# A change to a kernel

A Trainium2 kernel in raw Bass. Each change is traced through the code before it is run; then its result is given, and at the end why.

## The inputs

From the reference program:

~~~python
kernel_name = 'mk_gnn_resnorm_d2_gnn_r8_6b7390'
~~~

The reference program's inputs, by name, type and shape:

~~~text
x: float32 [1250, 512]
src: int32 [21250]
dst: int32 [21250]
edge_weight: float32 [21250]
node_vec1: float32 [1250, 1]
L0_gnn_f_w1: float32 [64, 16]
L0_gnn_f_b1: float32 [16]
L0_gnn_f_w2: float32 [16, 16]
L0_gnn_f_b2: float32 [16]
L0_gnn_s1_w: float32 [4, 16, 512]
L0_gnn_s1_b: float32 [4, 512]
L0_gnn_b1_w: float32 [4, 16, 512]
L0_gnn_b1_b: float32 [4, 512]
L0_gnn_wq: float32 [4, 512, 512]
L0_gnn_bq: float32 [4, 512]
L0_gnn_wk: float32 [4, 512, 512]
L0_gnn_bk: float32 [4, 512]
L0_gnn_wv: float32 [4, 512, 512]
L0_gnn_bv: float32 [4, 512]
L0_gnn_wo: float32 [4, 512, 512]
L0_gnn_bo: float32 [4, 512]
L0_gnn_s2_w: float32 [4, 16, 512]
L0_gnn_s2_b: float32 [4, 512]
L0_gnn_b2_w: float32 [4, 16, 512]
L0_gnn_b2_b: float32 [4, 512]
L0_gnn_m_w1: float32 [4, 512, 512]
L0_gnn_m_b1: float32 [4, 512]
L0_gnn_m_w2: float32 [4, 512, 512]
L0_gnn_m_b2: float32 [4, 512]
L1_gnn_weight: float32 [512, 512]
~~~

## The kernel

This version passes the check below. Parts that the changes do not touch are left out, as marked.

~~~python
from contextlib import ExitStack
import concourse.bass as bass
from concourse import mybir
ALU = mybir.AluOpType
ACT = mybir.ActivationFunctionType
AX = mybir.AxisListType
F32 = mybir.dt.float32
F32R = mybir.dt.float32r
BF16 = mybir.dt.bfloat16
F16 = mybir.dt.float16
I32 = mybir.dt.int32
P = 128
N = 1250
NT = -(-N // P)
NP = NT * P
LAST = N - (NT - 1) * P
D = 512
KT = D // P
H = 4
DH = D // H
LAYERS = 4
C16 = 16
FREQS = 32
EPS = 1e-5
SCALE = float(DH) ** -0.5
ABSENT = -1e30
E = 21250
GK = 3
GE = GK * P
NG = -(-E // GE)
# ... lines 31 to 34 left out
AHEAD = SBUFS - 1
UNROLL_G = 2 * CHUNK_G
ET = NG * GK
FULL_G = E // GE
TAIL_E = E - FULL_G * GE
GROUPS = NT // 2
# ... lines 41 to 46 stand in the diff
BIG = 3.0e38
COND_PART = (0, 0, 0, 1, 1, 2)
WEIGHT_PART = (0, 1, 2, 0, 1, 0)
START = NT
CW_TAIL = 2 * NT * N - (4 * NP + 2 * KT * NP + 4 * NP)
# ... lines 52 to 55 left out
WT_ROUNDS = ((0, 4), (4, 8), (8, NT))
# ... lines 57 to 65 left out
assert H * NT % LBUFS == 0
QKO = KT
MLP1 = QKO + 3 * H
MLP2 = MLP1 + KT
JOBS = ("v0", "v1", "qk0", "v2", "v3", "qk1", "v4", "v5", "qk2", "v6", "v7", "qk3", "v8", "qk4", "v9")
PER = dict(
    cond_ready=2 * NT, stats_ready=2 * NT, rstd_ready=2 * NT, y_ready=2 * NT, y_turned=2 * NT,
# ... lines 73 to 82 stand in the diff
    bias_cur=1,
)
def build(nc, T, out):
    ctx = ExitStack()
    with ctx:
        def sb(name, shape, dt, c=ctx):
            return c.enter_context(nc.sbuf_tensor(name, shape, dt))
        def sem(name):
            return ctx.enter_context(nc.semaphore(name))
        w_dram = nc.dram_tensor("w_table", [NT, P, N], F32).ap()
        l_dram = nc.dram_tensor("l_table", [NT, P, N], F32).ap()
        w_stack = nc.dram_tensor("w_stack", [SLOTS, C16, CKINDS, LAYERS, D], BF16).ap()
# ... lines 95 to 101 stand in the diff
        bn = sb("bn", [P, 2, 6], F32)
        mv = sb("mv", [P, 2 * NT, 2], F32)
        rs = sb("rs", [P, 2 * NT], F32)
        tiny = sb("tiny", [P, 1], F32)
# ... lines 106 to 112 stand in the diff
        fcol = sb("fcol", [64, 3], F32)
        fcol_i = sb("fcol_i", [64, 1], I32)
        oT_hi = sb("oT_hi", [P, PAIR], F32R)
        oT_lo = sb("oT_lo", [P, PAIR], F32R)
        with ExitStack() as prep:
            row_raw = sb("row_raw", [KINDS + CKINDS * C16, LAYERS * D], F32, prep)
            row_part = [sb(f"row_part{i}", [KINDS + CKINDS * C16, LAYERS * D], BF16, prep) for i in range(2)]
        with ExitStack() as fin:
            lw_hi = sb("lw_hi", [P, KT, D], F32R, fin)
            lw_lo = sb("lw_lo", [P, KT, D], F32R, fin)
        piece = sb("piece", [P, 2, D], F32)
        wqk_hi = sb("wqk_hi", [P, 2, KT, DH], F32R)
        wqk_lo = sb("wqk_lo", [P, 2, KT, DH], F32R)
        wo_hi = sb("wo_hi", [P, D], F32R)
        wo_lo = sb("wo_lo", [P, D], F32R)
        with ExitStack() as prep:
            with ExitStack() as late:
                cpart = [sb(f"cpart{i}", [C16, NP], BF16, late) for i in range(3)]
# ... lines 131 to 137 left out
        with ExitStack() as tables:
            CW = sb("CW", [P, 2, NT, N], F32, tables)
# ... lines 140 to 185 left out
        with ExitStack() as fin:
            z_hi = sb("z_hi", [P, NT, D], F32R, fin)
            z_lo = sb("z_lo", [P, NT, D], F32R, fin)
        v_hi = sb("v_hi", [P, NT, D], F32R)
        v_lo = sb("v_lo", [P, NT, D], F32R)
        with ExitStack() as start_of_layer:
            wv_hi = sb("wv_hi", [P, KT, D], F32R, start_of_layer)
            wv_lo = sb("wv_lo", [P, KT, D], F32R, start_of_layer)
        with ExitStack() as fin:
            lw_raw = sb("lw_raw", [P, KT, D], F32, fin)
# ... lines 196 to 200 left out
        with ExitStack() as start_of_layer:
            y1 = sb("y1", [P, 3, D], F32, start_of_layer)
        prob = sb("prob", [P, 3, NP], F32)
        ps = ctx.enter_context(nc.psum_tensor("ps", [P, 8 * 512], F32))
        def bank(b, lo=0, hi=512):
# ... lines 206 to 212 stand in the diff
        cond_raw, cond_hi, cond_parts, cstack_in, iota_set = (sem(n) for n in ("cond_raw", "cond_hi", "cond_parts", "cstack_in", "iota_set"))
        table_zero, edges_ready, edges_turned, eplan = (sem(n) for n in ("table_zero", "edges_ready", "edges_turned", "eplan"))
        flag_read = sem("flag_read")
        a_dist, a_onehot = sem("a_dist"), sem("a_onehot")
        e_win, e_parts, e_onehot, e_sum, e_added, e_chain = (sem(n) for n in ("e_win", "e_parts", "e_onehot", "e_sum", "e_added", "e_chain"))
        g_chain, g_onehot, g_sum, g_added = (sem(n) for n in ("g_chain", "g_onehot", "g_sum", "g_added"))
        tables_done, w_stored, mask_in, mask_ln, mask_done = (sem(n) for n in ("tables_done", "w_stored", "mask_in", "mask_ln", "mask_done"))
        x0_in = sem("x0_in")
        l_stored = sem("l_stored")
        l_in = [sem(f"l_in{i}") for i in range(LBUFS)]
        lw_in, lw_turned, lw_hi_done, lw_split = (sem(n) for n in ("lw_in", "lw_turned", "lw_hi_done", "lw_split"))
        fchain, fstats, frstd, x1_ready, x1_turned, x1_hi, x1_split = (sem(n) for n in ("fchain", "fstats", "frstd", "x1_ready", "x1_turned", "x1_hi", "x1_split"))
        fvar, x0_bn = sem("fvar"), sem("x0_bn")
        pool_passed, dve_passed, act_passed = sem("pool_passed"), sem("dve_passed"), sem("act_passed")
        z_ready, z_hi_done, z_split, pad_zero = (sem(n) for n in ("z_ready", "z_hi_done", "z_split", "pad_zero"))
        wt_in = [sem(f"wt_in{i}") for i in range(3)]
        wt_turned, wt_hi_done, wt_split, agg_ready, agg_added, res_ready = (sem(n) for n in ("wt_turned", "wt_hi_done", "wt_split", "agg_ready", "agg_added", "res_ready"))
        stored = [sem(f"stored{i}") for i in range(2)]
# ... lines 231 to 237 left out
        def nt(t):
            return slice(t * P, (t + 1) * P)
# ... lines 240 to 257 left out
        def piece_parts(n):
            raw = piece[:, n % 2, :]
            if n < QKO:
                return raw, wv_hi[:, n, :], wv_lo[:, n, :]
            if n >= MLP1:
                which, t = divmod(n - MLP1, KT)
                return raw, mw_hi[which][:, t, :], mw_lo[which][:, t, :]
            what = (n - QKO) % 3
            if what == 2:
                return raw, wo_hi[:], wo_lo[:]
            return raw.rearrange("p (t n) -> p t n", t=KT), wqk_hi[:, what], wqk_lo[:, what]
# ... lines 269 to 274 left out
        def _(sp):
            for s in counted:
                sp.sem_inc(s, START)
            sp.wait_ge(pre_set, 1)
            sp.dma_start(sin_a[:, 0:N], T["node_vec1"].rearrange("n o -> o n").broadcast_to([64, N])).then_inc(noise_in, 16)
            sp.dma_start(f_w1[:], T["L0_gnn_f_w1"]).then_inc(f_in, 16)
            sp.dma_start(f_b1[:, 0:1], T["L0_gnn_f_b1"].rearrange("(c o) -> c o", o=1)).then_inc(f_in, 16)
            sp.wait_ge(pre_set, 2)
            sp.dma_start(f_w2[0:C16, :], T["L0_gnn_f_w2"]).then_inc(f_in, 16)
            sp.dma_start(f_w2[32:33, :], T["L0_gnn_f_b2"].rearrange("(o c) -> o c", o=1)).then_inc(f_in, 16)
            sp.wait_ge(pre_set, 4)
            rows = FULL_G * GE
            for dst, src in ((src_i[:], T["src"]), (dst_i[:], T["dst"]), (ef[:, 3, :], T["edge_weight"])):
                sp.dma_start(dst[0:FULL_G, :], src[0:rows].rearrange("(g e) -> g e", e=GE)).then_inc(edge_in, 16)
                sp.dma_start(dst[FULL_G:NG, 0:TAIL_E], src[rows:E].rearrange("(o e) -> o e", o=1)).then_inc(edge_in, 16)
            sp.dma_start(dst_i[FULL_G:NG, TAIL_E:GE],
                         T["dst"][E - (GE - TAIL_E):E].rearrange("(o e) -> o e", o=1)).then_inc(edge_in, 16)
            for i, name in enumerate(("L0_gnn_bq", "L0_gnn_bk", "L0_gnn_m_b1")):
                rows = slice(i * LAYERS * KT, (i + 1) * LAYERS * KT)
                sp.dma_start(bias_rows[rows, :], T[name].rearrange("l (t p) -> (l t) p", p=P)).then_inc(bias_in, 16)
            for k, name in enumerate(("s1_b", "s2_b", "b1_b", "b2_b", "bv", "bo", "m_b2")):
                sp.dma_start(row_raw[k:k + 1, :], T["L0_gnn_" + name].rearrange("(o l) d -> o (l d)", o=1)).then_inc(rows_in, 16)
            for k, name in enumerate(("s1_w", "s2_w", "b1_w", "b2_w")):
                rows = slice(KINDS + k * C16, KINDS + (k + 1) * C16)
                sp.dma_start(row_raw[rows, :].rearrange("j (l d) -> j l d", l=LAYERS),
                             T["L0_gnn_" + name].rearrange("l j d -> j l d")).then_inc(rows_in, 16)
            sp.wait_ge(cond_parts, 1)
            for i, part in enumerate(COND_PART):
                sp.dma_start(cstack[i * C16:(i + 1) * C16, :], cpart[part][:]).then_inc(cstack_in, 16)
            sp.wait_ge(pre_set, 5)
            sp.wait_ge(cstack_in, 16 * SLOTS)
            sp.dma_start(x[:, 0:NT - 1, :], T["x"][0:(NT - 1) * P, :].rearrange("(t p) d -> p t d", p=P)).then_inc(x_in, 16)
            sp.dma_start(x[0:LAST, NT - 1, :], T["x"][(NT - 1) * P:N, :]).then_inc(x_in, 16)
            sp.wait_ge(row_parts, 3)
            for i, part in enumerate(WEIGHT_PART):
                for k in range(CKINDS):
                    sp.dma_start(w_stack[i, :, k].rearrange("j l d -> j (l d)"),
# ... lines 312 to 359 stand in the diff
            sp.dma_start(x0[:, 0:NT - 1, :], T["x"][0:(NT - 1) * P, :].rearrange("(t p) d -> p t d", p=P)).then_inc(x0_in, 16)
            sp.dma_start(x0[0:LAST, NT - 1, :], T["x"][(NT - 1) * P:N, :]).then_inc(x0_in, 16)
            sp.wait_ge(S["o_ready"], START + LAYERS * PER["o_ready"])
            sp.dma_start(lw_raw[:], T["L1_gnn_weight"].rearrange("(t p) d -> p t d", p=P)).then_inc(lw_in, 16)
            sp.wait_ge(pad_zero, 1)
            for j in range(NT):
                if j >= 3:
                    sp.wait_ge(wt_turned, 3 * (j - 2))
                sp.dma_start(prob[:, j % 3, 0:N], w_dram[j]).then_inc(wt_in[j % 3], 16)
# ... lines 369 to 375 left out
        def _(pool):
# ... lines 377 to 381 left out
            pool.wait_ge(iota_set, 3)
            pool.iota(iota_i[:], [[1, NP]], base=0, channel_multiplier=0).then_inc(iota_set, 1)
            pool.affine_select(out=ident[:], in_=ident[:], pattern=[[-1, P]], compare_op=ALU.not_equal,
# ... lines 385 to 391 stand in the diff
            for i in range(2):
                pool.wait_ge(row_parts, i + 1)
                pool.tensor_tensor(row_raw[:], row_raw[:], row_part[i][:], ALU.subtract).then_inc(rchain, 1)
# ... lines 395 to 400 left out
            with pool.If(flag < 1):
                with pool.Fori(0, NCH // 2) as i:
                    for c in range(2):
                        pool.wait_ge(e_win, i * 2 + c + 1)
                        pool.wait_ge(bias_in, 48)
                        for part in range(3):
                            oh = win[:, c, :, 0, :].rearrange("p (g b) w -> p g b w", b=GK)
                            o = win[:, c, :, 1 + part, :].rearrange("p (g b) w -> p g b w", b=GK)
                            wp = wpart[:, part, bass.ds(i * UNROLL_G + c * CHUNK_G, CHUNK_G), :]
                            m = pool.tensor_tensor(o, oh, wp.unsqueeze(3).to_broadcast([P, CHUNK_G, GK, WIN]), ALU.mult)
                        m.then_inc(e_parts, 1)
                pool.wait_ge(e_parts, NCH)
            for t in range(NT - 1):
                pool.wait_ge(S["stats_ready"], START + t + 1)
# ... lines 415 to 421 stand in the diff
                    pool.sem_inc(pool_passed, 1)
                def rsqrt(n):
                    i = n % (2 * NT)
                    wait("stats_ready", n + 1)
                    settled()
# ... lines 427 to 441 stand in the diff
                                       hT_hi[:, c % 2, 2 * half_:2 * half_ + 2, :].bitcast(F32), ALU.subtract)\
                        .then_inc(S["h_split"], 1)
# ... lines 444 to 473 stand in the diff
                rsqrt(2 * NT - 1)
                for c in range(GROUPS):
                    h_rest(c, 0)
                    h_rest(c, 1)
                    if c == 0:
# ... lines 479 to 487 stand in the diff
                i = n % 4
                pool.wait_ge(fstats, n + 1)
                pool.tensor_scalar(rs[:, i:i + 1], mv[:, i, 1:2], EPS, None, ALU.add).then_inc(fvar, 1)
# ... lines 491 to 493 left out
        def _(act):
# ... lines 495 to 498 left out
            act.activation(cpart32[:], ps[0:C16, 0:NP], ACT.Exp, bias=f_b1[:, 1:2], scale=-1.0).then_inc(hexp, 1)
            for i in range(3):
                act.wait_ge(rchain, i + 1)
                act.activation(row_part[i][:], row_raw[:], ACT.Copy).then_inc(row_parts, 1)
            act.wait_ge(cond_raw, 1)
            act.activation(cpart[0][:], ps[0:C16, 3 * 512:3 * 512 + NP], ACT.Copy).then_inc(cond_hi, 1)
            act.wait_ge(eplan, 2)
            flag = act.value_load(grow_i[0:1, NG:NG + 1], min_val=0, max_val=1)
            with act.If(flag < 1):
                def distance(group, j):
                    act.activation(dist[:, j % 2, :], iota_h[:], ACT.Abs, bias=eT[:, 0, GK - 1, group], scale=-1.0).then_inc(a_dist, 1)
                distance(slice(0, 1), 0)
                with act.Fori(0, NG // UNROLL_G) as i:
                    for j in range(UNROLL_G):
                        act.wait_ge(a_onehot, START + i * UNROLL_G + j)
                        act.sem_inc(act_passed, 1)
                        distance(bass.ds(i * UNROLL_G + j + 1, 1), j + 1)
                        act.wait_ge(a_dist, START + i * UNROLL_G + j + 1)
                        act.wait_ge(e_sum, START + i * UNROLL_G + j - AHEAD)
                        act.activation(onehot[:, j % SBUFS, GK - 1, :], dist[:, j % 2, :], ACT.Relu, bias=1.0, scale=-1.0)\
                           .then_inc(a_onehot, 1)
            for t in range(NT):
                if t == 0:
                    act.wait_ge(tables_done, 1)
                    act.wait_ge(flag_read, 1)
                    act.wait_ge(iota_set, 7)
# ... lines 525 to 533 stand in the diff
                    t = n % NT
                    wait("y_turned", n + 1)
                    act.activation(yT_hi[:, :, nt(t)], bank(5 + n % 2).rearrange("p (k c) -> p k c", k=KT),
                                   ACT.Copy).then_inc(S["y_hi"], 1)
                def qk_hi_(h, c):
                    wait("qk_ready", GROUPS * h + c + 1)
# ... lines 540 to 543 left out
                def v_hi_(t):
                    wait("v_ready", t + 1)
                    act.activation(v_hi[:, t, :], bank(job_bank(f"v{t}")), ACT.Copy).then_inc(S["v_hi"], 1)
                def exp(i):
                    wait("masked", i + 1)
                    buf = prob[:, i % 3, 0:N]
                    act.activation(buf, buf, ACT.Exp, bias=nmax[:, i % 4:i % 4 + 1], scale=-1.0,
                                   accum_out=rsum[:, i % 4:i % 4 + 1]).then_inc(S["exped"], 1)
                    wait("masked", i + 1)
                    act.dma_start(Lr[:, i % LBUFS, 0:N], l_dram[(i + LBUFS) % NT]).then_inc(l_in[i % LBUFS], 16)
                def pt_hi_(h, g, r):
                    n = (GROUPS * h + g) * 5 + r
                    wait("turned", n + 1)
                    if r == 0:
                        wait("o_ready", GROUPS * h + g)
                    o, i = round_view(PT_hi, n, r)
                    act.activation(o, i, ACT.Copy).then_inc(S["pt_hi"], 1)
                def o_hi_(h, g):
                    wait("o_ready", GROUPS * h + g + 1)
                    wait("wo_ready", NT * h + 2 * g)
                    act.activation(oT_hi[:], bank(7, 0, PAIR), ACT.Copy).then_inc(S["o_hi"], 1)
                def relu(c, half_):
# ... lines 566 to 570 left out
                        wait("m2_ready", 2 * (c - 1))
                    for i in range(2):
                        t = 2 * half_ + i
# ... lines 574 to 595 stand in the diff
                    if t == 1:
                        wait("bias_cur", 1)
                    if t:
# ... lines 599 to 605 left out
                for h in range(H):
                    for g in range(GROUPS):
                        last, more = g == GROUPS - 1, h < H - 1
# ... lines 609 to 612 left out
                        for r in range(5):
# ... lines 614 to 618 left out
                            for n in pieces(h, g, r):
                                piece_hi(n)
                    o_hi_(h, GROUPS - 1)
                    if h < H - 1:
# ... lines 623 to 626 left out
                for n in range(2):
                    piece_hi(MLP2 + n)
                for c in range(GROUPS):
# ... lines 630 to 632 left out
                    relu(c, 1)
                    if c < GROUPS - 1:
                        y_hi_(NT + 2 * c + 3)
# ... lines 636 to 641 stand in the diff
            for t in range(NT):
                act.wait_ge(x1_turned, t + 1)
                act.activation(yT_hi[:, :, nt(t)], bank(5 + t % 2).rearrange("p (k c) -> p k c", k=KT), ACT.Copy)\
                   .then_inc(x1_hi, 1)
                if t:
                    act.wait_ge(z_ready, t)
                    act.activation(z_hi[:, t - 1, :], bank(3 + (t - 1) % 2), ACT.Copy).then_inc(z_hi_done, 1)
            act.wait_ge(z_ready, NT)
            act.activation(z_hi[:, NT - 1, :], bank(3 + (NT - 1) % 2), ACT.Copy).then_inc(z_hi_done, 1)
            for j in range(NT):
                for r, (lo, hi) in enumerate(WT_ROUNDS):
# ... lines 653 to 656 left out
                    act.activation(WT_hi[:, j % 2, lo:hi, :], bank(5 + n % 2, 0, (hi - lo) * P).rearrange("p (k c) -> p k c", c=P),
                                   ACT.Copy).then_inc(wt_hi_done, 1)
        @block.vector
        def _(dve):
            dve.memset(sin_a[:, N:NP], 0.0).then_inc(pre_set, 1)
            dve.memset(f_w2[:], 0.0).then_inc(pre_set, 1)
            dve.memset(cstack[SLOTS * C16:STACK, :], 1.0).then_inc(dchain, 1)
# ... lines 664 to 694 left out
            dve.wait_ge(rows_in, 16 * (KINDS + CKINDS))
            dve.tensor_scalar(row_raw[0:2, :], row_raw[0:2, :], 1.0, None, ALU.add).then_inc(rchain, 1)
            dve.wait_ge(f_in, 16 * 4)
            dve.tensor_scalar(f_b1[:, 1:2], f_b1[:, 0:1], -1.0, None, ALU.mult).then_inc(hsilu, 1)
# ... lines 699 to 702 left out
            cols = GK * NG
# ... lines 704 to 723 left out
            dve.tensor_tensor(hcond[0:C16, :], sin_b[0:C16, :], cpart32[:], ALU.mult).then_inc(hsilu, 1)
# ... lines 725 to 749 left out
            with dve.If(flag < 1):
                with dve.Fori(0, NG // UNROLL_G) as i:
                    for j in range(UNROLL_G):
# ... lines 753 to 760 left out
                        ahead = bass.ds(i * UNROLL_G + j + AHEAD, 1)
# ... lines 762 to 771 left out
                dve.wait_ge(e_chain, START + 3 * NG)
            with dve.Else():
                with dve.Fori(0, NT) as s:
                    with dve.Fori(0, NG) as g:
                        for b in range(GK):
                            step = s * NG * GK + g * GK + b
                            dve.wait_ge(g_chain, START + 3 * step)
# ... lines 779 to 782 left out
                            dve.wait_ge(g_chain, START + 3 * step + 1)
# ... lines 784 to 788 left out
                            for k in range(2):
                                dst = CW[:, k, bass.ds(s, 1), :].rearrange("p o n -> p (o n)")
                                dve.tensor_tensor(dst, dst, ps[:, k * 1536:k * 1536 + N], ALU.add).then_inc(g_chain, 1)
                dve.wait_ge(g_chain, START + 3 * NT * ET)
            dve.memset(viol[:], 0.0).then_inc(tables_done, 1)
            def absences(t):
                if t >= 2:
                    dve.wait_ge(mask_done, t - 1)
                dve.tensor_scalar(absent[:, t % 2, :], CW[:, 0, t, :], 0.0, ABSENT, ALU.is_equal, ALU.mult).then_inc(mask_in, 1)
            dve.wait_ge(x_in, 32)
            absences(0)
            for t in range(NT):
# ... lines 801 to 806 left out
                dve.scalar_tensor_tensor(out=CW[:, 0, t, :], in0=lnt[:, t % 2, :], scalar=1.0 / SCALE,
                                         in1=absent[:, t % 2, :], op0=ALU.mult, op1=ALU.add).then_inc(mask_done, 1)
                if t < NT - 1:
                    dve.wait_ge(S["bn_done"], START + t + 1)
                    dve.bn_aggr(mv[:, t, :], bn[:, t % 2, :]).then_inc(S["stats_ready"], 1)
            dve.wait_ge(mask_done, NT)
            with dve.Fori(0, LAYERS) as l:
                def wait(name, n):
                    dve.wait_ge(S[name], START + l * PER[name] + n)
                def settled():
                    dve.sem_inc(dve_passed, 1)
                def stats(n):
                    if n < NT:
                        wait("x_mlp", n - NT + 1)
                    elif n < 2 * NT:
                        wait("x_added", (H - 1) * NT + n % NT + 1)
# ... lines 823 to 832 left out
                def center(n):
# ... lines 834 to 839 left out
                    dve.scalar_tensor_tensor(out=y, in0=x[:, n % NT, :], scalar=mv[:, n, 0:1], in1=bank(b),
                                             op0=ALU.subtract, op1=ALU.mult).then_inc(S["centered"], 1)
                def norm(n):
                    y, b = rows_of(n)
                    wait("centered", n + 1)
                    wait("rstd_ready", n + 1)
                    dve.scalar_tensor_tensor(out=y, in0=y, scalar=rs[:, n:n + 1], in1=bank(b + 1),
                                             op0=ALU.mult, op1=ALU.add).then_inc(S["y_ready"], 1)
                def y_lo_(n):
                    wait("y_hi", n + 1)
                    dve.tensor_tensor(yT_lo[:, :, nt(n % NT)], bank(5 + n % 2).rearrange("p (k c) -> p k c", k=KT),
                                      yT_hi[:, :, nt(n % NT)].bitcast(F32), ALU.subtract).then_inc(S["y_split"], 1)
                def qk_lo_(h, c):
                    wait("qk_hi", GROUPS * h + c + 1)
                    b = qk_bank(h, c)
                    for i, (hi, lo) in enumerate(((q_hi, q_lo), (k_hi, k_lo))):
                        m = dve.scalar_tensor_tensor(out=lo[:, pair(c)], in0=bank(b, i * PAIR, (i + 1) * PAIR),
                                                     scalar=bias[:, i, h:h + 1], in1=hi[:, pair(c)].bitcast(F32),
                                                     op0=ALU.add, op1=ALU.subtract)
                    m.then_inc(S["qk_split"], 1)
                def v_lo_(t):
                    wait("v_hi", t + 1)
                    dve.tensor_tensor(v_lo[:, t, :], bank(job_bank(f"v{t}")), v_hi[:, t, :].bitcast(F32),
                                      ALU.subtract).then_inc(S["v_split"], 1)
                def mask(i):
                    wait("scores_ready", i + 1)
                    if i >= 3:
                        g, j = divmod(i - 3, 2)
                        wait("turned", 5 * g + (5 if j else 3))
                    dve.wait_ge(l_in[i % LBUFS], l * (16 * H * NT // LBUFS) + 16 * (i // LBUFS + 1))
                    settled()
                    off = (i % 2) * N
                    dve.tensor_tensor_reduce(prob[:, i % 3, 0:N], ps[:, off:off + N], Lr[:, i % LBUFS, 0:N], -SCALE, BIG,
                                             ALU.add, ALU.min, nmax[:, i % 4:i % 4 + 1]).then_inc(S["masked"], 1)
                def recip(i):
                    r = slice(i % 4, i % 4 + 1)
# ... lines 876 to 882 stand in the diff
                    wait("pt_hi", n + 1)
                    hi, i = round_view(PT_hi, n, r)
                    lo, _ = round_view(PT_lo, n, r)
                    dve.tensor_tensor(lo, i, hi.bitcast(F32), ALU.subtract).then_inc(S["pt_split"], 1)
                def o_lo_(h, g):
                    wait("o_hi", GROUPS * h + g + 1)
                    dve.tensor_tensor(oT_lo[:], bank(7, 0, PAIR), oT_hi[:].bitcast(F32), ALU.subtract).then_inc(S["o_split"], 1)
                def add_wo(h, t):
                    i = NT * h + t
# ... lines 892 to 898 stand in the diff
                for t in range(2):
                    center(t)
                    norm(t)
                for t in range(NT):
# ... lines 903 to 911 left out
                    if t + 2 < NT:
                        norm(t + 2)
# ... lines 914 to 921 left out
                for h in range(H):
                    for g in range(GROUPS):
                        last, more = g == GROUPS - 1, h < H - 1
# ... lines 925 to 996 left out
            def z_lo_(t):
                dve.wait_ge(z_hi_done, t + 1)
                dve.tensor_tensor(z_lo[:, t, :], bank(3 + t % 2), z_hi[:, t, :].bitcast(F32), ALU.subtract).then_inc(z_split, 1)
            dve.wait_ge(S["x_mlp"], START + LAYERS * NT)
            dve.wait_ge(x0_in, 32)
            residual(0)
            for t in range(KT):
                dve.wait_ge(lw_hi_done, t + 1)
                dve.tensor_tensor(lw_lo[:, t, :], bank(5 + t % 2), lw_hi[:, t, :].bitcast(F32), ALU.subtract).then_inc(lw_split, 1)
# ... lines 1006 to 1048 left out
        def _(pe):
            def mm(o, a, b, start, stop):
                return pe.matmul(o, a, b, start=start, stop=stop)
            def mm3(o, a_hi, a_lo, b_hi, b_lo, start, stop):
                mm(o, a_hi, b_hi, start, False)
                mm(o, a_hi, b_lo, False, False)
                return mm(o, a_lo, b_hi, False, stop)
# ... lines 1056 to 1062 left out
            cols = GK * NG
# ... lines 1064 to 1095 left out
            with pe.Else():
                with pe.Fori(0, NT) as s:
                    with pe.Fori(0, NG) as g:
                        for b in range(GK):
                            step = s * NG * GK + g * GK + b
                            pe.wait_ge(g_onehot, step + 1)
                            pe.wait_ge(g_chain, START + 3 * step)
# ... lines 1103 to 1108 left out
            pe.wait_ge(cstack_in, 16 * SLOTS)
            pe.wait_ge(tables_done, 1)
            with pe.Fori(0, LAYERS) as l:
                m_last = [("v_split", NT)]
                def wait(name, n):
                    pe.wait_ge(S[name], START + l * PER[name] + n)
# ... lines 1115 to 1117 left out
                def cond(n):
# ... lines 1119 to 1126 left out
                    elif n == NT:
                        wait("masked", H * NT)
# ... lines 1129 to 1133 left out
                def turn_y(n):
# ... lines 1135 to 1139 left out
                    if n in (NT, NT + 1):
                        wait("pt_split", PER["pt_split"] - 1 + n - NT)
# ... lines 1142 to 1157 left out
                def qk(h, c):
# ... lines 1159 to 1161 left out
                    elif c < 3:
                        wait("masked", NT * h)
                    else:
                        wait("qk_split", GROUPS * h + c - 2)
                    if c == 0:
                        wait("piece_split", QKO + 3 * h + 2)
# ... lines 1168 to 1172 left out
                    m.then_inc(S["qk_ready"], 1)
                def values(t):
                    wait("y_split", t + 1)
                    job_bank_free(f"v{t}")
                    if t == 0:
                        wait("piece_split", QKO)
                    o = bank(job_bank(f"v{t}"))
                    mm(o, cstack[:, nt(t)], stacks[:, BV, :], True, False)
                    for k in range(KT):
                        m = mm3(o, yT_hi[:, k, nt(t)], yT_lo[:, k, nt(t)], wv_hi[:, k, :], wv_lo[:, k, :], False, k == KT - 1)
                    m.then_inc(S["v_ready"], 1)
                def scores(i, chunks):
                    for b in chunks:
                        if b in (0, 2, 3):
                            wait("masked", i if b == 2 else max(i - 1, 0))
                        lo, hi = max(b * 512, (i % 2) * N), min((b + 1) * 512, (i % 2 + 1) * N)
                        off = (i % 2) * N
                        m = mm3(ps[:, lo:hi], q_hi[:, nt(i % NT)], q_lo[:, nt(i % NT)], k_hi[:, lo - off:hi - off],
                                k_lo[:, lo - off:hi - off], True, True)
                    return m
                def scores_a(h, t, part):
                    i = NT * h + t
                    if part == 0:
                        scores(i, (0, 1) if t % 2 == 0 else (3, 4))
                    else:
                        scores(i, (2,)).then_inc(S["scores_ready"], 1)
# ... lines 1199 to 1205 stand in the diff
                        wait("pt_split", n - 1)
                    for at, (j, d) in enumerate(ROUNDS[r]):
                        m = pe.transpose(bank(5 + n % 2, at * P, (at + 1) * P), prob[:, (NT * h + 2 * g + j) % 3, d * P:(d + 1) * P],
                                         ident[:])
                    m.then_inc(S["turned"], 1)
                def out_heads(h, g):
                    take_m("o_split", GROUPS * h + g + 1)
                    order = (8, 9, 0, 1, 2, 3, 4, 5, 6, 7)
                    for d in order:
                        if d in (8, 0, 4):
                            wait("pt_split", (GROUPS * h + g) * 5 + {8: 3, 0: 4, 4: 5}[d])
                        m = mm3(bank(7, 0, PAIR), v_hi[:, d, h * DH:(h + 1) * DH], v_lo[:, d, h * DH:(h + 1) * DH], PT_hi[:, d, :], PT_lo[:, d, :],
                                d == order[0], d == order[-1])
                    m.then_inc(S["o_ready"], 1)
                def project(h, g, j):
                    t = 2 * g + j
                    take_m("x_added", NT * h + t + 1)
                    if j == 0:
                        wait("o_split", GROUPS * h + g + 1)
# ... lines 1225 to 1233 stand in the diff
                        wait("h_relu", n - 1)
                    if half_ == 0:
                        wait("y_split", NT + 2 * c + 2)
                    if n == 0:
                        wait("piece_split", MLP2)
                    for i in range(2):
                        t = 2 * half_ + i
                        for k in range(KT):
                            m = mm3(bank(2 + half_, i * PAIR, (i + 1) * PAIR), mw_hi[0][:, k, nt(t)], mw_lo[0][:, k, nt(t)],
                                    yT_hi[:, k, pair(c)], yT_lo[:, k, pair(c)], k == 0, k == KT - 1)
                    m.then_inc(S["h_ready"], 1)
                def mlp_out(t):
                    c, j = divmod(t, 2)
                    if j:
                        take_m("x_mlp", t + 1)
                    elif t:
                        wait("x_mlp", t - 1)
                    if j == 0:
                        wait("h_split", 2 * c + 2)
# ... lines 1253 to 1259 stand in the diff
                    m.then_inc(S["m2_ready"], 1)
                pe.wait_ge(stacks1_in, l * 16 * 2 + 16 * 2)
                cond(0)
# ... lines 1263 to 1271 left out
                pe.wait_ge(stacks2_in, l * 16 * 3 + 16 * 3)
# ... lines 1273 to 1277 left out
                for h in range(H):
                    for g in range(GROUPS):
                        last, more = g == GROUPS - 1, h < H - 1
# ... lines 1281 to 1324 left out
            pe.wait_ge(S["y_split"], START + LAYERS * PER["y_split"])
# ... lines 1326 to 1351 left out
            def turn_w(j, r):
                n = 3 * j + r
                lo, hi = WT_ROUNDS[r]
# ... lines 1355 to 1381 left out
def kernel(**inputs):
# ... lines 1383 to 1388 left out
    T = {name: nc.dram_tensor(f"in_{name}_dram", a.shape, _mybir.dt.from_np(a.dtype), kind="ExternalInput").ap()
# ... lines 1390 to 1394 left out
~~~

## The check

Each version is built for the chip and then run in the instruction-level simulator with its race detector on. The run must end, and the outputs must be finite and agree with the reference within bounds. A version can fail by a data race, a semaphore race, a deadlock, NaN or inf, wrong values, a read of memory that it has not written, or a refusal by the build. The simulator fills memory that was never written with NaN and refuses most reads of bytes that still belong to an earlier tile. The race detector takes semaphore waits and drains, with what follows from them, as order. Queue order serves between TensorE's matmuls and transposes, except in the row-tile case below; on another engine it does not order a compute instruction's write after an earlier compute instruction's read, whatever the distance. It also counts as data races, when nothing orders them, two engines on one PSUM bank and 32-partition quadrant, reads included; two matmuls from different row tiles of one tiling mode into one bank and quadrant; and two Pool instructions in which different Q7 cores both read or both write the same 16 partitions, the cores being counted from each operand's start partition. A wait on an engine's compute instruction covers its earlier compute instructions. Most reads of SBUF or PSUM bytes last written under another tensor's name are refused, padding included.

## Change 1, to the kernel above

~~~diff
--- before.py
+++ after.py
@@ -41,6 +41,8 @@
 PAIR = 2 * P
 SLOTS = 6
 STACK = SLOTS * C16 + 3
+MB2_AT = 5
+AHEAD_PIECES = KT + 2
 S1, S2, B1, B2, BV, BO, MB2 = range(7)
 KINDS, CKINDS = 7, 4
 BIAS_ROWS = 3 * LAYERS * KT
@@ -73,10 +75,10 @@
     y_hi=2 * NT, y_split=2 * NT,
     qk_ready=H * GROUPS, qk_hi=H * GROUPS, qk_split=H * GROUPS,
     v_ready=NT, v_hi=NT, v_split=NT,
-    scores_ready=H * NT, masked=H * NT, exped=H * NT, recip_ready=H * NT, probs_ready=H * NT,
+    scores_ready=H * NT, masked=H * NT, exped=H * NT, recip_ready=H * NT,
     turned=H * GROUPS * 5, pt_hi=H * GROUPS * 5, pt_split=H * GROUPS * 5,
     o_ready=H * GROUPS, o_hi=H * GROUPS, o_split=H * GROUPS,
-    wo_ready=H * NT, x_added=H * NT,
+    wo_ready=H * NT, x_added=H * NT, bo_added=NT,
     bn_done=2 * NT, centered=2 * NT, inverted=H * NT, var_eps=2 * NT, h_ready=2 * GROUPS, h_relu=2 * GROUPS, h_split=2 * GROUPS,
     m2_ready=NT, x_mlp=NT,
     piece_hi=4 * H + 2 * KT, piece_split=4 * H + 2 * KT, pads_zero=3,
@@ -95,7 +97,8 @@
         b_stack = nc.dram_tensor("b_stack", [3, KINDS, LAYERS, D], BF16).ap()
         ident = sb("ident", [P, P], F32)
         cstack = sb("cstack", [STACK, NP], BF16)
-        stacks = sb("stacks_sb", [STACK, KINDS, D], BF16)
+        stacks = sb("stacks_sb", [STACK, KINDS - 1, D], BF16)
+        bo_rows = sb("bo_rows", [P, D], F32)
         bias_all = sb("bias_all", [P, 3, LAYERS, KT], F32)
         bias = sb("bias", [P, 3, KT], F32)
         half = sb("half", [P, 1], F32)
@@ -106,7 +109,7 @@
         nmax = sb("nmax", [P, 4], F32)
         rsum = sb("rsum", [P, 4], F32)
         rinv = sb("rinv", [P, 4], F32)
-        rnorm = sb("rnorm", [P, 4], F32)
+        rnorm = sb("rnorm", [P, 8], F32)
         f_w1 = sb("f_w1", [64, C16], F32)
         f_w2 = sb("f_w2", [33, C16], F32)
         f_b1 = sb("f_b1", [C16, 2], F32)
@@ -206,7 +209,7 @@
             return ps[:, b * 512 + lo:b * 512 + hi]
         S = {name: sem(name) for name in PER}
         piece_in = [sem(f"piece_in{i}") for i in range(2)]
-        stacks1_in, stacks2_in = sem("stacks1_in"), sem("stacks2_in")
+        stacks1_in, stacks2_in, bo_in = sem("stacks1_in"), sem("stacks2_in"), sem("bo_in")
         noise_in, f_in, bias_in, x_in, edge_in = (sem(n) for n in ("noise_in", "f_in", "bias_in", "x_in", "edge_in"))
         pre_set, rows_in, row_parts, stack_out, stack_zero = (sem(n) for n in ("pre_set", "rows_in", "row_parts", "stack_out", "stack_zero"))
         rchain, dchain, sin_ready, emb_ready, hraw, hexp, hsilu = (sem(n) for n in ("rchain", "dchain", "sin_ready", "emb_ready", "hraw", "hexp", "hsilu"))
@@ -312,48 +315,62 @@
                                  row_part[part][KINDS + k * C16:KINDS + (k + 1) * C16, :]).then_inc(stack_out, 16)
             for part in range(3):
                 sp.dma_start(b_stack[part].rearrange("k l d -> k (l d)"), row_part[part][0:KINDS, :]).then_inc(stack_out, 16)
+            def load_stacks(l, w, b, loaded):
+                sp.dma_start(stacks[0:SLOTS * C16, w, :],
+                             w_stack[:, :, w, bass.ds(l, 1), :].rearrange("i j k o d -> (i j) k (o d)")).then_inc(loaded, 16)
+                sp.dma_start(stacks[SLOTS * C16:STACK, b, :],
+                             b_stack[:, b, bass.ds(l, 1), :].rearrange("i k o d -> i k (o d)")).then_inc(loaded, 16)
+            def start_rows(l):
+                load_stacks(l, slice(S1, CKINDS, 2), slice(S1, BV + 1, 2), stacks1_in)
+                sp.dma_start(bo_rows[:], T["L0_gnn_bo"][bass.ds(l, 1), :].broadcast_to([P, D])).then_inc(bo_in, 16)
+            def load_piece(l, n):
+                sp.wait_ge(S["piece_split"], START + l * PER["piece_split"] + n - 1)
+                dst = piece[:, n % 2, :]
+                if QKO <= n < MLP1:
+                    h, what = divmod(n - QKO, 3)
+                    if what < 2:
+                        w = T[("L0_gnn_wq", "L0_gnn_wk")[what]]
+                        src = w[bass.ds(l, 1), :, h * DH:(h + 1) * DH].rearrange("o (t p) n -> p (o t) n", p=P)
+                        dst = dst.rearrange("p (t n) -> p t n", t=KT)
+                    else:
+                        src = T["L0_gnn_wo"][bass.ds(l, 1), h * DH:(h + 1) * DH, :].rearrange("o p n -> p (o n)")
+                else:
+                    name, t = ("L0_gnn_wv", n) if n < QKO else (("L0_gnn_m_w1", n - MLP1) if n < MLP2 else ("L0_gnn_m_w2", n - MLP2))
+                    src = T[name][bass.ds(l, 1), t * P:(t + 1) * P, :].rearrange("o p n -> p (o n)")
+                sp.dma_start(dst, src).then_inc(piece_in[n % 2], 16)
+            sp.wait_ge(stack_zero, 1)
+            sp.wait_ge(stack_out, 16 * (SLOTS * CKINDS + 3))
+            start_rows(0)
+            for n in range(2):
+                load_piece(0, n)
             sp.wait_ge(tables_done, 1)
             sp.dma_start(w_dram.rearrange("t p n -> p t n"), CW[:, 1]).then_inc(w_stored, 16)
             sp.wait_ge(w_stored, 16)
-            sp.wait_ge(stack_zero, 1)
-            sp.wait_ge(stack_out, 16 * (SLOTS * CKINDS + 3))
             for t in range(NT):
                 sp.wait_ge(mask_done, t + 1)
                 sp.dma_start(l_dram[t], CW[:, 0, t, :]).then_inc(l_stored, 16)
+            for n in range(2, AHEAD_PIECES):
+                load_piece(0, n)
             sp.wait_ge(l_stored, 16 * NT)
             for i in range(LBUFS):
                 sp.dma_start(Lr[:, i, 0:N], l_dram[i]).then_inc(l_in[i], 16)
-            with sp.Fori(0, LAYERS) as l:
-                def load_stacks(w, b, loaded):
-                    sp.dma_start(stacks[0:SLOTS * C16, w, :],
-                                 w_stack[:, :, w, bass.ds(l, 1), :].rearrange("i j k o d -> (i j) k (o d)")).then_inc(loaded, 16)
-                    sp.dma_start(stacks[SLOTS * C16:STACK, b, :],
-                                 b_stack[:, b, bass.ds(l, 1), :].rearrange("i k o d -> i k (o d)")).then_inc(loaded, 16)
-                def load_piece(n):
-                    sp.wait_ge(S["piece_split"], START + l * PER["piece_split"] + max(n - 1, 0))
-                    dst = piece[:, n % 2, :]
-                    if QKO <= n < MLP1:
-                        h, what = divmod(n - QKO, 3)
-                        if what < 2:
-                            w = T[("L0_gnn_wq", "L0_gnn_wk")[what]]
-                            src = w[bass.ds(l, 1), :, h * DH:(h + 1) * DH].rearrange("o (t p) n -> p (o t) n", p=P)
-                            dst = dst.rearrange("p (t n) -> p t n", t=KT)
-                        else:
-                            src = T["L0_gnn_wo"][bass.ds(l, 1), h * DH:(h + 1) * DH, :].rearrange("o p n -> p (o n)")
-                    else:
-                        name, t = ("L0_gnn_wv", n) if n < QKO else (("L0_gnn_m_w1", n - MLP1) if n < MLP2 else ("L0_gnn_m_w2", n - MLP2))
-                        src = T[name][bass.ds(l, 1), t * P:(t + 1) * P, :].rearrange("o p n -> p (o n)")
-                    sp.dma_start(dst, src).then_inc(piece_in[n % 2], 16)
-                sp.wait_ge(S["v_ready"], START + l * PER["v_ready"])
-                load_stacks(slice(S1, CKINDS, 2), slice(S1, BV + 1, 2), stacks1_in)
-                for n in range(QKO + 2):
-                    load_piece(n)
+            def layer(l, ahead):
                 sp.wait_ge(S["m2_ready"], START + l * NT)
-                load_stacks(slice(S2, CKINDS, 2), slice(S2, BO + 1, 2), stacks2_in)
-                sp.dma_start(stacks[SLOTS * C16:STACK, MB2:KINDS, :],
+                load_stacks(l, slice(S2, CKINDS, 2), slice(S2, CKINDS, 2), stacks2_in)
+                sp.dma_start(stacks[SLOTS * C16:STACK, MB2_AT:MB2_AT + 1, :],
                              b_stack[:, MB2:KINDS, bass.ds(l, 1), :].rearrange("i k o d -> i k (o d)")).then_inc(stacks2_in, 16)
-                for n in range(QKO + 2, PER["piece_split"]):
-                    load_piece(n)
+                if ahead:
+                    sp.wait_ge(S["v_ready"], START + l * PER["v_ready"] + NT)
+                    sp.wait_ge(S["bo_added"], START + l * PER["bo_added"] + NT)
+                    start_rows(l + 1)
+                for n in range(AHEAD_PIECES, PER["piece_split"]):
+                    load_piece(l, n)
+                if ahead:
+                    for n in range(AHEAD_PIECES):
+                        load_piece(l + 1, n)
+            with sp.Fori(0, LAYERS - 1) as l:
+                layer(l, True)
+            layer(LAYERS - 1, False)
             sp.wait_ge(S["masked"], START + LAYERS * PER["masked"])
             for i in range(LBUFS):
                 sp.wait_ge(l_in[i], 16 * (LAYERS * H * NT // LBUFS + 1))
@@ -385,7 +402,7 @@
                                fill=1.0, base=0, channel_multiplier=1).then_inc(iota_set, 1)
             pool.memset(half[:], -0.5).then_inc(iota_set, 1)
             pool.memset(tiny[:], 2.0 ** -60).then_inc(iota_set, 1)
-            pool.memset(stacks[0:SLOTS * C16, CKINDS:KINDS, :], 0.0).then_inc(stack_zero, 1)
+            pool.memset(stacks[0:SLOTS * C16, CKINDS:KINDS - 1, :], 0.0).then_inc(stack_zero, 1)
             pool.wait_ge(stack_zero, 1)
             pool.memset(CW[:, 0], 0.0).then_inc(table_zero, 1)
             pool.wait_ge(table_zero, 1)
@@ -415,7 +432,7 @@
                 pool.tensor_scalar(rs[:, t:t + 1], mv[:, t, 1:2], EPS, None, ALU.add).then_inc(S["var_eps"], 1)
                 pool.wait_ge(S["var_eps"], START + t + 1)
                 pool.tensor_tensor(rs[:, t:t + 1], rs[:, t:t + 1], half[:], ALU.pow).then_inc(S["rstd_ready"], 1)
-            with pool.Fori(0, LAYERS) as l:
+            def layer(l, ahead):
                 def wait(name, n):
                     pool.wait_ge(S[name], START + l * PER[name] + n)
                 def settled():
@@ -427,15 +444,13 @@
                     pool.tensor_scalar(rs[:, i:i + 1], mv[:, i, 1:2], EPS, None, ALU.add).then_inc(S["var_eps"], 1)
                     wait("var_eps", n + 1)
                     pool.tensor_tensor(rs[:, i:i + 1], rs[:, i:i + 1], half[:], ALU.pow).then_inc(S["rstd_ready"], 1)
-                def rest(n):
-                    wait("piece_hi", n + 1)
+                def rest(n, after=0):
+                    wait("piece_hi", after * PER["piece_hi"] + n + 1)
                     raw, hi, lo = piece_parts(n)
                     pool.tensor_tensor(lo, raw, hi.bitcast(F32), ALU.subtract).then_inc(S["piece_split"], 1)
-                def norm(i):
-                    wait("recip_ready", i + 1)
-                    settled()
-                    buf, r = prob[:, i % 3, 0:N], rnorm[:, i % 4:i % 4 + 1]
-                    pool.tensor_scalar(buf, buf, r, 1.0, ALU.mult, ALU.mult).then_inc(S["probs_ready"], 1)
+                def add_bo(t):
+                    wait("centered", t + 1)
+                    pool.tensor_tensor(x[:, t, :], x[:, t, :], bo_rows[:], ALU.add).then_inc(S["bo_added"], 1)
                 def h_rest(c, half_):
                     wait("h_relu", 2 * c + half_ + 1)
                     pool.tensor_tensor(hT_lo[:, c % 2, 2 * half_:2 * half_ + 2, :], h32[:, half_],
@@ -444,30 +459,22 @@
                 wait("h_relu", 0)
                 settled()
                 pool.tensor_copy(bias[:], bias_all[:, :, bass.ds(l, 1), :].rearrange("p k o t -> p k (o t)")).then_inc(S["bias_cur"], 1)
-                for n in range(QKO + 2):
-                    rest(n)
                 rsqrt(NT - 1)
                 wait("y_turned", NT)
                 settled()
                 for b in range(3):
                     pool.memset(prob[:, b, N:NP], 0.0).then_inc(S["pads_zero"], 1)
-                norm(0)
-                norm(1)
+                pool.wait_ge(bo_in, l * 16 + 16)
+                for t in range(NT):
+                    add_bo(t)
                 for h in range(H):
                     for g in range(GROUPS):
-                        if g < GROUPS - 1:
-                            norm(NT * h + 2 * g + 2)
                         for r in range(5):
                             for n in pieces(h, g, r):
                                 rest(n)
                         if h == H - 1 and g:
                             rsqrt(NT + 2 * g - 2)
                             rsqrt(NT + 2 * g - 1)
-                        if g < GROUPS - 1:
-                            norm(NT * h + 2 * g + 3)
-                    if h < H - 1:
-                        norm(NT * (h + 1))
-                        norm(NT * (h + 1) + 1)
                 for n in range(2):
                     rest(MLP2 + n)
                 rsqrt(2 * NT - 2)
@@ -479,9 +486,19 @@
                         for n in range(2, KT):
                             rest(MLP2 + n)
                     if c:
+                        if ahead and c < GROUPS - 1:
+                            rest(2 * c - 2, 1)
+                            rest(2 * c - 1, 1)
                         for t in (2 * c - 2, 2 * c - 1):
                             rsqrt(2 * NT + t)
                 rsqrt(3 * NT - 2)
+            for n in range(AHEAD_PIECES):
+                pool.wait_ge(S["piece_hi"], START + n + 1)
+                raw, hi, lo = piece_parts(n)
+                pool.tensor_tensor(lo, raw, hi.bitcast(F32), ALU.subtract).then_inc(S["piece_split"], 1)
+            with pool.Fori(0, LAYERS - 1) as l:
+                layer(l, True)
+            layer(LAYERS - 1, False)
             pool.wait_ge(S["m2_ready"], START + LAYERS * NT)
             pool.memset(prob[:, :, N:NP], 0.0).then_inc(pad_zero, 1)
             for n in range(2 * NT):
@@ -525,9 +542,13 @@
                 if t >= 2:
                     act.wait_ge(mask_done, t - 1)
                 act.activation(lnt[:, t % 2, :], CW[:, 0, t, :], ACT.Ln, bias=tiny[:]).then_inc(mask_ln, 1)
+            for n in range(AHEAD_PIECES):
+                act.wait_ge(piece_in[n % 2], 16 * (n // 2 + 1))
+                raw, hi, _ = piece_parts(n)
+                act.activation(hi, raw, ACT.Copy).then_inc(S["piece_hi"], 1)
             act.wait_ge(w_stored, 16)
             act.wait_ge(l_stored, 16 * NT)
-            with act.Fori(0, LAYERS) as l:
+            def layer(l, ahead):
                 def wait(name, n):
                     act.wait_ge(S[name], START + l * PER[name] + n)
                 def y_hi_(n):
@@ -574,22 +595,18 @@
                         for o in (h32[:, half_, i, :], hT_hi[:, c % 2, t, :]):
                             m = act.activation(o, bank(2 + half_, i * PAIR, (i + 1) * PAIR), ACT.Relu, bias=bias[:, 2, t:t + 1])
                     m.then_inc(S["h_relu"], 1)
-                def piece_hi(n):
-                    if n < QKO:
-                        wait("o_ready", 0)
-                    elif n >= MLP2:
+                def piece_hi(n, after=0):
+                    if n < QKO or n >= MLP2:
                         wait("o_ready", H * GROUPS)
                     elif n >= MLP1:
                         wait("masked", H * NT)
                     elif (n - QKO) % 3 < 2:
-                        wait("qk_ready", GROUPS * ((n - QKO) // 3))
+                        wait("qk_ready", GROUPS * ((n - QKO) // 3 + after * H))
                     else:
                         wait("wo_ready", NT * ((n - QKO) // 3))
-                    act.wait_ge(piece_in[n % 2], l * 8 * PER["piece_split"] + 16 * (n // 2 + 1))
+                    act.wait_ge(piece_in[n % 2], (l + after) * 8 * PER["piece_split"] + 16 * (n // 2 + 1))
                     raw, hi, _ = piece_parts(n)
                     act.activation(hi, raw, ACT.Copy).then_inc(S["piece_hi"], 1)
-                for n in range(QKO + 2):
-                    piece_hi(n)
                 wait("m2_ready", 0)
                 for t in range(NT):
                     y_hi_(t)
@@ -636,6 +653,12 @@
                     if c == 0:
                         for n in range(2, KT):
                             piece_hi(MLP2 + n)
+                    elif ahead and c < GROUPS - 1:
+                        piece_hi(2 * c - 2, 1)
+                        piece_hi(2 * c - 1, 1)
+            with act.Fori(0, LAYERS - 1) as l:
+                layer(l, True)
+            layer(LAYERS - 1, False)
             for t in range(KT):
                 act.wait_ge(lw_turned, t + 1)
                 act.activation(lw_hi[:, t, :], bank(5 + t % 2), ACT.Copy).then_inc(lw_hi_done, 1)
@@ -876,7 +899,7 @@
                     wait("exped", i + 1)
                     dve.reciprocal(rinv[:, r], rsum[:, r]).then_inc(S["inverted"], 1)
                     wait("inverted", i + 1)
-                    dve.scalar_tensor_tensor(out=rnorm[:, r], in0=nmax[:, r], scalar=-ABSENT * SCALE * 0.1, in1=rinv[:, r],
+                    dve.scalar_tensor_tensor(out=rnorm[:, i % 8:i % 8 + 1], in0=nmax[:, r], scalar=-ABSENT * SCALE * 0.1, in1=rinv[:, r],
                                              op0=ALU.is_lt, op1=ALU.mult).then_inc(S["recip_ready"], 1)
                 def pt_lo_(h, g, r):
                     n = (GROUPS * h + g) * 5 + r
@@ -892,7 +915,11 @@
                     wait("wo_ready", i + 1)
                     if h:
                         wait("x_added", i - NT + 1)
-                    dve.tensor_tensor(x[:, t, :], bank(7), x[:, t, :], ALU.add).then_inc(S["x_added"], 1)
+                    else:
+                        wait("bo_added", t + 1)
+                    wait("recip_ready", i + 1)
+                    dve.scalar_tensor_tensor(out=x[:, t, :], in0=bank(7), scalar=rnorm[:, i % 8:i % 8 + 1], in1=x[:, t, :],
+                                             op0=ALU.mult, op1=ALU.add).then_inc(S["x_added"], 1)
                 def add_mlp(t):
                     wait("m2_ready", t + 1)
                     dve.tensor_tensor(x[:, t, :], bank(4 + 3 * (t % 2)), x[:, t, :], ALU.add).then_inc(S["x_mlp"], 1)
@@ -1199,7 +1226,7 @@
                 def turn(h, g, r):
                     n = (GROUPS * h + g) * 5 + r
                     if r in (0, 2):
-                        wait("probs_ready", NT * h + 2 * g + (1 if r == 0 else 2))
+                        wait("exped", NT * h + 2 * g + (1 if r == 0 else 2))
                     if n < 2:
                         wait("y_split", NT - 1 + n)
                     else:
@@ -1225,9 +1252,7 @@
                     if g == 0 and j == 0:
                         wait("piece_split", QKO + 3 * h + 3)
                     cols = slice(j * P, (j + 1) * P)
-                    if h == 0:
-                        mm(bank(7), cstack[:, nt(t)], stacks[:, BO, :], True, False)
-                    mm3(bank(7), oT_hi[:, cols], oT_lo[:, cols], wo_hi[:], wo_lo[:], h > 0, True).then_inc(S["wo_ready"], 1)
+                    mm3(bank(7), oT_hi[:, cols], oT_lo[:, cols], wo_hi[:], wo_lo[:], True, True).then_inc(S["wo_ready"], 1)
                 def hidden(c, half_):
                     n = 2 * c + half_
                     if c:
@@ -1253,7 +1278,7 @@
                     if t == 0:
                         wait("piece_split", MLP2 + KT)
                     o = bank(4 + 3 * j)
-                    mm(o, cstack[:, nt(t)], stacks[:, MB2, :], True, False)
+                    mm(o, cstack[:, nt(t)], stacks[:, MB2_AT, :], True, False)
                     for k in range(KT):
                         m = mm3(o, hT_hi[:, c % 2, k, nt(j)], hT_lo[:, c % 2, k, nt(j)], mw_hi[1][:, k, :], mw_lo[1][:, k, :],
                                 False, k == KT - 1)
~~~

### Trace

1. Hunks in order.
- Constants: `MB2_AT = 5`, `AHEAD_PIECES = 6`.
- PER: `probs_ready` goes, `bo_added=NT` comes.
- SBUF: `stacks` has 6 kinds, `bo_rows` [P, 512] F32 is new, `rnorm` has 8 columns. The semaphore `bo_in` is new.
- SP: stacks1, `bo_rows` and pieces 0 and 1 load before `tables_done`. Pieces 2 to 5 follow the mask stores. Later layers' first rows and six pieces load one layer ahead.
- Pool: the zero memset covers kinds 4 and 5. `norm` is removed, `add_bo` is added, and the first six low parts move to a prologue or to the previous layer's MLP.
- ACT: `piece_hi` moves likewise, ahead of the `w_stored` and `l_stored` waits.
- DVE: `recip` writes `rnorm[:, i % 8]`; `add_wo` scales bank 7 by it.
- PE: `turn` waits on `exped`; the BO matmul goes; `mlp_out` reads `MB2_AT`.

2. Stacks indices. `slice(S1, CKINDS, 2)` is 0, 2 and `slice(S1, BV + 1, 2)` is 0, 2, 4. Stacks2 loads 1, 3, and MB2 goes to slot 5 from `MB2:KINDS`, one kind. Rows 0 to 95 of slots 4 and 5 are zeroed, and SP waits `stack_zero`. Stacks2 still has three DMAs per layer (48) and stacks1 two (32). Both fit the PE waits `l * 16 * 3 + 16 * 3` and `l * 16 * 2 + 16 * 2`.

3. Can `start_rows(l + 1)` overwrite rows in use? SP waits `v_ready` at NT, which covers PE's earlier `cond` matmuls and `values`. It also waits `bo_added` at NT, which covers every Pool read of `bo_rows`. These two waits close it.

4. Piece counts. `piece_split` is 4*4 + 8 = 24 per layer, 12 per buffer, so `8 * 24 = 192` matches 12*16. `load_piece(1, 0)` waits START + 23, so piece 22, in buffer 0, is finished. `load_piece(1, 1)` waits START + 24. `load_piece(0, 0)` waits START - 1, already met by SP's own `sem_inc(s, START)`. Pieces in MLP groups c = 1, 2, 3 are 0-1, 2-3, 4-5: six, the same on ACT and Pool.

5. Do early pieces land on prep data? `piece` is allocated where `row_raw` was freed. Before piece 0, SP waits `row_parts` 3 (the last ACT read of `row_raw`) and all of `stack_out`. That closes the piece buffers. ACT's prologue also writes `wv_hi` and `wqk_hi` before its `w_stored` and `l_stored` waits; the allocations that place `wv_hi` against CW, `lnt` and `absent` are left out, so this stays undecided. The same goes for what overlies `wv_hi` during the MLP.

6. Does the startup cycle? Piece 2 needs Pool's split of piece 0, which needs ACT's copy after its Ln loop and Pool's arrival after `stats_ready` 9. Those come from the DVE mask loop, which needs none of pieces 2 to 5. In the layers, Pool's ten `add_bo` need `centered` up to 10; reaching `y_turned` NT has already required those centers. No cycle appears.

7. `add_bo`: is x free? `centered` t + 1 covers DVE's read of x[t] and earlier DVE work. For h = 0 DVE then waits `bo_added` t + 1. Operands are SBUF, all on partitions 0 to 127, so Pool cores keep their own partitions. The three bf16 parts through a ones row were the same bias, so the value agrees.

8. `add_wo` operands: one PSUM tensor, a [P, 1] SBUF scalar, one SBUF tensor. This is legal, since the Trainium skill's PSUM page limits VectorE to one PSUM tensor input. Bank 7 holds query rows on partitions, so the per-row factor commutes through PV and Wo. Its write is covered by `wait("recip_ready", i + 1)`.

9. Can `rnorm` slot i % 8 be rewritten before `add_wo(i - 8)` has read it? In `recip(i)` the wait on `inverted` covers earlier DVE instructions, so issue order is what matters. `o_hi_(h, g)` waits `wo_ready` 2g while bank 7 still holds group g's output, so project(g - 1) precedes out_heads(g), and bank 7 must be drained first. `mask(2G+3)` and `mask(2G+4)` need turns of group G, whose `pt_hi` waits `o_ready` G. Hence `add_wo(2G - 3)` is earlier: distance 6 or 7. Eight slots hold, and 40 tiles per layer keep the phase.

10. What else did `probs_ready` order? First `nmax`: `mask(i)` rewrites column i % 4, read by `recip(i - 4)`. The old chain forced `recip(i - 3)` to be issued before `mask(i)`, and that DVE order is unchanged. Its `inverted` wait covers `recip(i - 4)`. This is safe.

11. Second, the padding. Pool issues `pool.memset(prob[:, b, N:NP], 0.0).then_inc(S["pads_zero"], 1)` each layer, columns 1250 to 1279. Formerly `norm(0)` followed on Pool, and PE's wait on `probs_ready` covered the earlier memsets. Now `turn` has only `wait("exped", ...)`, which ACT increments. Its transpose for d = 9 reads `prob[..., 1152:1280]`, including those 30 columns.

12. Is there another path from the memsets to the first d = 9 transpose (h = 0, g = 0)? `exp` waits `masked`. `mask` waits `scores_ready`, `turned` and `l_in`. `turn` adds `y_split` and `pt_split`. `bias_cur` and `rsqrt(NT - 1)` precede the memsets on Pool. `piece_split` 6, awaited by qk, is now complete before the layer's memsets. The first Pool signals after them are `bo_added`, met by SP before `start_rows(l + 1)` and by DVE in `add_wo(0, 0)`, and the split of piece 6, met in `project`. The waits in `add_wo` and `project` are after out_heads(0, 0), which consumes d = 9; SP's is followed by the load of piece 6, which ACT copies only after `pt_hi_(0, 0, 1)`. No printed line waits on `pads_zero`; some DVE and PE loop lines are left out.

13. The pad of `prob` slot 0 also lies where the earlier `y1` was freed, so a late memset could expose an old name's bytes. In ordinary timing Pool writes the pads soon after `y_turned` NT, well before the first exp has finished. The unordered pair is therefore met as a race first.

14. Forecast: index, count and slot changes hold. The removed Pool normalisation was the visible edge ordering the pad memsets before PE's transposes, and nothing printed replaces it. A data race between Pool's write of `prob[:, b, 1250:1280]` and PE's read is expected. The left-out lines, and the unseen placement of `wv_hi`, leave some doubt.

Verdict before the run: it fails with a data race (chance of passing: 32 in 100).

### Result

The version passed the check. It also gave the right result on a Trainium2 chip.

## Why change 1 passed

A near version deadlocked:

~~~text
DeadlockException: Deadlock detected!
simulate(): machine quiescent with 7 timeline(s) still parked — deadlock:
  Core 0: ACT waits for PL, PL waits for ACT.
  The program has branches, so an instruction said to be still to come may never run.
  Core 0: ACT is stuck at I-2476 (EventSemaphore, just before kernel.py:596): h_split (Sem132) is 14 and must be >= 15. PL I-848 (TensorTensor, kernel.py:456) adds 1 on each pass of its loop, and PL is stuck in that loop at I-872; 19 more instructions would add to it.
[cut]
~~~

From that version to this one:

~~~diff
--- before.py
+++ after.py
@@ -355,10 +355,10 @@
             for i in range(LBUFS):
                 sp.dma_start(Lr[:, i, 0:N], l_dram[i]).then_inc(l_in[i], 16)
-            def layer(l, more):
+            def layer(l, ahead):
                 sp.wait_ge(S["m2_ready"], START + l * NT)
                 load_stacks(l, slice(S2, CKINDS, 2), slice(S2, CKINDS, 2), stacks2_in)
                 sp.dma_start(stacks[SLOTS * C16:STACK, MB2_AT:MB2_AT + 1, :],
                              b_stack[:, MB2:KINDS, bass.ds(l, 1), :].rearrange("i k o d -> i k (o d)")).then_inc(stacks2_in, 16)
-                if more:
+                if ahead:
                     sp.wait_ge(S["v_ready"], START + l * PER["v_ready"] + NT)
                     sp.wait_ge(S["bo_added"], START + l * PER["bo_added"] + NT)
@@ -366,5 +366,5 @@
                 for n in range(AHEAD_PIECES, PER["piece_split"]):
                     load_piece(l, n)
-                if more:
+                if ahead:
                     for n in range(AHEAD_PIECES):
                         load_piece(l + 1, n)
@@ -433,5 +433,5 @@
                 pool.wait_ge(S["var_eps"], START + t + 1)
                 pool.tensor_tensor(rs[:, t:t + 1], rs[:, t:t + 1], half[:], ALU.pow).then_inc(S["rstd_ready"], 1)
-            def layer(l, more):
+            def layer(l, ahead):
                 def wait(name, n):
                     pool.wait_ge(S[name], START + l * PER[name] + n)
@@ -487,5 +487,5 @@
                             rest(MLP2 + n)
                     if c:
-                        if more and c < GROUPS - 1:
+                        if ahead and c < GROUPS - 1:
                             rest(2 * c - 2, 1)
                             rest(2 * c - 1, 1)
@@ -549,5 +549,5 @@
             act.wait_ge(w_stored, 16)
             act.wait_ge(l_stored, 16 * NT)
-            def layer(l, more):
+            def layer(l, ahead):
                 def wait(name, n):
                     act.wait_ge(S[name], START + l * PER[name] + n)
@@ -654,5 +654,5 @@
                         for n in range(2, KT):
                             piece_hi(MLP2 + n)
-                    elif more and c < GROUPS - 1:
+                    elif ahead and c < GROUPS - 1:
                         piece_hi(2 * c - 2, 1)
                         piece_hi(2 * c - 1, 1)
~~~

The easiest place to break is the ahead split shared by ACT and Pool. For c = 1, 2, 3 ACT must copy and Pool must split next-layer pieces 0 to 5 under the same condition. ACT's body also runs `last, more = g == GROUPS - 1, h < H - 1`, which leaves `more` False after h = H - 1. This version's parameter is `ahead`, which that line does not rebind, so `elif ahead and c < GROUPS - 1:` still runs `piece_hi(2 * c - 2, 1)`.

The near version named the parameter `more`. ACT therefore skipped every ahead copy, while Pool's printed loop does not rebind it and still called `rest(0, 1)`. That call waits `piece_hi` at START + 24 + 1 = 35; without the copies layer 0 ends at 34.

The message fits. `h_split` is 14 = START + 4, so Pool finished the four calls for c = 0 and 1 of layer 0. ACT wants 15, which `h_rest(2, 0)` would give. The message names ACT and Pool as waiting on each other; that Pool's wait is the one in `rest(0, 1)` is likely, as its semaphore is not shown. The deciding rule, Python's rebinding of a function parameter, comes from the code.

The trace in hindsight. Steps 13 and 14 went wrong; what steps 11 and 12 read off the printed lines is true, and step 12 says itself that lines are left out. Step 13 took the pair to be unordered, and step 14 forecast the race from that. "nothing printed replaces it" turned the absence of a printed wait into a forecast race. The printed code pointed the other way: `pads_zero=3` stands in `PER`, each of the three memsets ends in `.then_inc(S["pads_zero"], 1)`, and the change drops `probs_ready` but keeps this counter. A counter scaled per layer suggests a wait on it in the lines left out, such as one for all three. The pass shows that the checker found the memsets ordered before the transposes; which wait does it is not shown. The bytes of the old `y1` in step 13, raised as a second fault, are not a fault the checker found in the passing version either.

Step 4 said "six, the same on ACT and Pool" from the loop bounds alone. It never asked whether the guard keeps its value down to the MLP loop. The count holds, but only because `ahead` differs from the `more` assigned in ACT's h, g loop, a printed line that no step visited.

To carry over. When a loop body becomes a function with a flag that guards matching work on two engines, check that no assignment inside either body rebinds the flag before its use. A semaphore that the change keeps incrementing per layer is evidence of a wait on it, so the lack of a printed wait does not establish a race.
